# A change to a kernel

A Trainium2 kernel in raw Bass. Each change is traced through the code before it is run; then its result is given, and at the end why.

## The inputs

The reference program's inputs, by name, type and shape:

~~~text
x: float32 [128, 64, 128]
ctx_1024: float32 [128, 64, 128]
mask_Bx1x1xS2_if1: int32 [128, 1, 1, 64]
g_xattn: float32 [2]
g_ffn: float32 [2]
L0_xattn_Wq: float32 [128, 128]
L0_xattn_bq: float32 [128]
L0_xattn_Wk: float32 [128, 128]
L0_xattn_bk: float32 [128]
L0_xattn_Wv: float32 [128, 128]
L0_xattn_bv: float32 [128]
L0_xattn_Wo: float32 [128, 128]
L0_xattn_bo: float32 [128]
L0_ffn_router_w: float32 [8, 128]
L0_ffn_W1: float32 [8, 128, 512]
L0_ffn_b1: float32 [8, 512]
L0_ffn_W2: float32 [8, 512, 128]
L0_ffn_b2: float32 [8, 128]
L1_xattn_Wv: float32 [8, 8]
L1_xattn_Wk: float32 [8, 8]
L1_xattn_Wq: float32 [8, 8]
L1_xattn_Wo: float32 [128, 128]
L1_xattn_bo: float32 [128]
L1_ffn_gate_w: float32 [128, 4]
L1_ffn_gate_b: float32 [4]
L1_ffn_dp_w1: float32 [128, 64]
L1_ffn_dp_b1: float32 [64]
L1_ffn_dp_w2: float32 [64, 1]
L1_ffn_dp_b2: float32 [1]
L1_ffn_ew1: float32 [4, 128, 256]
L1_ffn_eb1: float32 [4, 256]
L1_ffn_ew2: float32 [4, 256, 128]
L1_ffn_eb2: float32 [4, 128]
~~~

## The kernel

This version passes the check below. Parts that the changes do not touch are left out, as marked.

~~~python
import numpy as np
import concourse.bass as bass
from concourse import mybir
from contextlib import ExitStack
F32 = mybir.dt.float32
BF16 = mybir.dt.bfloat16
I32 = mybir.dt.int32
ALU = mybir.AluOpType
ACT = mybir.ActivationFunctionType
AX = mybir.AxisListType.X
P = 128
B, S, DM = 128, 64, 128
H, DK = 16, 8
TOK = B * S
TILES = TOK // P
GROUPS = TILES // 2
GT = 2 * P
VW = 2 * DK + 2
E0, F0 = 8, 512
FB0 = F0 // P
E1, F1 = 4, 256
FB1 = F1 // P
HD1 = DM // 2
ET = 256
NT = 2 * TOK // ET + E0
RE = TOK + ET * (E0 + 1)
EPS = 1e-5
BIG = 3e38
NEG = -1e20
SCALES = (DK ** -0.5, DM ** -0.5)
ROUND = 12582912.0
C_ID, C_TRI, C_IND = 0, 128, 256
C_BLK = 384
C_DESC = C_BLK + 4
C_BASE = C_DESC + E0
C_ROW = C_BASE + E0
C_THR = C_ROW + NT
C_TIE = C_THR + TOK // ET
C_ALL = C_TIE + E1 * E1
# ... lines 40 to 53 left out
def at(u, k, mult=1, add=0, per=2):
    if isinstance(u, int):
        return mult * (per * u + k) + add
    return u * (per * mult) + (mult * k + add)
SETUP = 16 * 20
LOOP0, LOOP1 = 6, GROUPS - 4
def carry(touch, value):
    if not isinstance(value, int):
        touch()
class Group:
    def __init__(self, u, k, layer):
        self.u, self.k, self.layer, self.par = u, k, layer, k % 2
    def plus(self, d):
        return Group(self.u, self.k + d, self.layer)
    def real(self):
        return not isinstance(self.u, int) or 0 <= self.k < GROUPS
    def at(self, mult=1, add=0):
        return at(self.u, self.k, mult, add)
    def count(self, mult=1, add=0):
        return at(self.u, self.k, mult, add + mult * GROUPS * self.layer)
    def half_count(self):
        return self.u * 16 + 16 * (self.k // 2 + 1 + GROUPS // 2 * self.layer)
    def block(self, add=0):
        return self.u + (self.k // 2 + add)
def ln_step(g):
    return at(g.u, g.k, 1, 3 + g.layer * (GROUPS + 4))
def wait(eng, sem, value):
    if not isinstance(value, int) or value > 0:
        eng.wait_ge(sem, value)
def build(nc, A, out):
    with ExitStack() as ctx:
        def sb(name, shape, dt=F32):
            return ctx.enter_context(nc.sbuf_tensor(name, shape, dt))
        def sem(name):
            return ctx.enter_context(nc.semaphore(name))
        ps_s = ctx.enter_context(nc.psum_tensor("ps_s", [P, 4, 512], F32))
        ps_p = ctx.enter_context(nc.psum_tensor("ps_p", [P, 2, 512], F32))
        ps_m = ctx.enter_context(nc.psum_tensor("ps_m", [P, 2, 512], F32))
        x = sb("x", [P, TILES, DM])
        xn3T = sb("xn3T", [P, TOK])
        cst = sb("cst", [P, C_ALL])
        tri = sb("tri", [P, P], BF16)
        ones = sb("ones", [P, P], BF16)
        ind = sb("ind", [2, P], BF16)
        negm = sb("negm", [2, TILES, S], BF16)
        wq = [sb(f"wq{i}", [P, DM]) for i in range(2)]
        wk = [sb(f"wk{i}", [P, DM]) for i in range(2)]
        wv = [sb(f"wv{i}", [P, DM]) for i in range(2)]
        wo = [sb(f"wo{i}", [P, DM]) for i in range(2)]
        bcol = sb("bcol", [P, 3])
        zcol = sb("zcol", [P, 1])
        bo = [sb(f"bo{i}", [P, DM]) for i in range(2)]
        orow = [sb(f"orow{i}", [P, DM]) for i in range(2)]
        gates = sb("gates", [P, 4])
        tg = sb("tg", [P, 4])
        wr0 = sb("wr0", [P, E0])
        wr1 = sb("wr1", [P, E1 + HD1])
        gb1 = sb("gb1", [P, E1])
        db1 = sb("db1", [P, HD1])
        dw2 = sb("dw2", [P, HD1])
# ... lines 114 to 116 left out
        b1a = sb("b1a", [P, E0 * FB0])
        b2a = sb("b2a", [P, E0, DM])
        v1 = sb("v1", [P, E1 * F1])
        v2 = sb("v2", [P, E1 * F1])
        c1 = sb("c1", [P, E1 * FB1])
        c2 = sb("c2", [P, E1, DM])
        ctxg = [sb(f"ctxg{i}", [P, 4, 2, S]) for i in range(2)]
        xn = [sb(f"xn{i}", [P, 2, DM]) for i in range(2)]
        xnT = [sb(f"xnT{i}", [P, GT]) for i in range(2)]
        qT = [sb(f"qT{i}", [P, GT]) for i in range(2)]
        bkb = [sb(f"bkb{i}", [P, 4]) for i in range(2)]
        Kbd = [sb(f"Kbd{i}", [P, 4, 4, S]) for i in range(2)]
        Vbd = [sb(f"Vbd{i}", [P, 4, 8, VW]) for i in range(2)]
        Pr = [sb(f"Pr{i}", [P, 4, 512]) for i in range(2)]
        mx = [sb(f"mx{i}", [P, 4, 8]) for i in range(2)]
        PT = [sb(f"PT{i}", [P, 512]) for i in range(4)]
        rden = sb("rden", [P, 2, 8, 2])
        On = [sb(f"On{i}", [P, 2, DM]) for i in range(2)]
        OT = [sb(f"OT{i}", [P, GT]) for i in range(2)]
        xc = [sb(f"xc{i}", [P, 2, DM]) for i in range(2)]
        xn2 = [sb(f"xn2{i}", [P, 2, DM]) for i in range(2)]
        xn2T = [sb(f"xn2T{i}", [P, GT]) for i in range(2)]
        st, mv, ve, rs = sb("st", [P, 4, 6]), sb("mv", [P, 4, 2]), sb("ve", [P, 4]), sb("rs", [P, 4])
        mhalf, eps4, spare, spare_v = sb("mhalf", [P, 4]), sb("eps4", [P, 4]), sb("spare", [1, 5]), sb("spare_v", [1, 4])
# ... lines 141 to 158 left out
        place = sb("place", [P, TILES // 4, 8], I32)
        d_all = sb("d_all", [P, TILES, E0])
        m2_all = sb("m2_all", [P, TILES])
        xs = sb("xs", [P, 4, DM])
        w_all = sb("w_all", [P, TILES, 2])
        p2 = sb("p2", [P, TILES])
        den = sb("den", [P, TILES])
        cnt = sb("cnt", [P, E0])
        cnti = sb("cnti", [1, E0], I32)
        cge = sb("cge", [P, E0, TOK // ET])
        ntl = sb("ntl", [P, E0])
        nend = sb("nend", [1, E0])
        oneE = sb("oneE", [1, E0])
        jump = sb("jump", [P, E0])
        tge = sb("tge", [1, NT, E0 - 1])
        tjump = sb("tjump", [1, NT, E0 - 1])
        tef = sb("tef", [1, NT])
        trf = sb("trf", [1, NT])
        tei = sb("tei", [1, NT], I32)
        tri_row = sb("tri_row", [1, NT], I32)
        zero = sb("zero", [P, ET])
        def late(col, n):
            return xn3T[:, col:col + n]
        w1s = [late(F0 * i, F0) for i in range(2)]
        w2s = [late(2 * F0 + F0 * i, F0) for i in range(2)]
        hT = [late(4 * F0 + FB0 * ET * i, FB0 * ET).rearrange("p (f t) -> p f t", f=FB0) for i in range(2)]
        EX = 4 * F0 + 2 * FB0 * ET
        xin = [late(EX + ET * i, ET).rearrange("p (t d) -> p t d", t=2) for i in range(4)]
        xinT = [late(EX + 4 * ET + ET * i, ET) for i in range(2)]
        yo = [late(EX + 6 * ET + ET * i, ET).rearrange("p (t d) -> p t d", t=2) for i in range(2)]
        maskn = xn3T[0:2, 0:TILES * S].bitcast(I32).rearrange("b (t k) -> b t k", t=TILES)
# ... lines 190 to 202 left out
        lists = nc.dram_tensor("lists", [E0 * RE, DM], F32, kind="Internal").ap()
        louts = nc.dram_tensor("louts", [NT * ET, DM], F32, kind="Internal").ap()
# ... lines 205 to 209 left out
        kq_bank, v_bank = ps_s[:, 1, :], ps_s[:, 3, :]
# ... lines 211 to 218 left out
        xt_done, kq_done, v_done, s_done, pt_done, pv_done = (sem(n) for n in (
            "xt_done", "kq_done", "v_done", "s_done", "pt_done", "pv_done"))
        ot_done, out_done, xt2_done, lg_done, rk_done = (sem(n) for n in (
            "ot_done", "out_done", "xt2_done", "lg_done", "rk_done"))
        xnT_ready, q_ready, kbd_ready, v_ready = (sem(n) for n in (
            "xnT_ready", "q_ready", "kbd_ready", "v_ready"))
        max_done, sub_done, exp_done, pt_ready = (sem(n) for n in ("max_done", "sub_done", "exp_done", "pt_ready"))
        rec_done, on_ready, ot_ready, xc_ready, x1_ready = (sem(n) for n in (
            "rec_done", "on_ready", "ot_ready", "xc_ready", "x1_ready"))
# ... lines 228 to 231 left out
        cnt_done, cnti_ready, plan_step, plan_ready, zeros_in = (sem(n) for n in (
            "cnt_done", "cnti_ready", "plan_step", "plan_ready", "zeros_in"))
# ... lines 234 to 248 left out
        def jobs(bank, g):
            if bank == 6:
                found = [("OT", g.plus(-2)), ("OUT", g.plus(-2)), ("O1", g.plus(-1))]
                if g.layer == 0 and g.par:
                    found.insert(0, ("RK", g.plus(-4)))
            else:
                found = [("XT", g.plus(1)), ("XT2", g.plus(-3)), ("LG", g.plus(-3)), ("O0", g.plus(-1))]
            return [j for j in found if j[1].real()]
        def bank_free(pe, bank, g, name):
            names = jobs(bank, g)
            i = [n for n, _ in names].index(name)
            before = names[:i]
            for back in range(1, 4):
                before = before or jobs(bank, g.plus(-back))
            if not before:
                return
            last, m = before[-1]
            if last == "RK":
                pe.wait_ge(rank_read, m.block(1))
            else:
                s_, mult, add = drained[last]
                pe.wait_ge(s_, m.count(mult, add))
        def steps(eng, layer, step):
            for s in range(-3, LOOP0):
                step(Group(0, s, layer))
            with eng.Fori(0, (LOOP1 - LOOP0) // 2) as u:
                step(Group(u, LOOP0, layer))
                step(Group(u, LOOP0 + 1, layer))
            for s in range(LOOP1, GROUPS + 5):
                step(Group(0, s, layer))
        def sl(t, n=1):
            return slice(t, t + n) if isinstance(t, int) else bass.ds(t, n)
        block = ctx.enter_context(nc.Block())
        @block.sync
        def _(sp):
# ... lines 284 to 299 left out
            def load_ctx(g):
                wait(sp, v_done, g.count(1, -1))
                sp.dma_start(ctxg[g.par][:, :, :, :].rearrange("p b i k -> p (b i k)"), A["ctxT"][:, sl(g.at(2 * GT), 2 * GT)]).then_inc(ctx_in[g.par], 16)
            def step(g):
                if g.plus(2).real():
# ... lines 305 to 327 left out
            def load_rows(u, k):
                wait(sp, et_done, at(u, k, 1, -3, 4))
                r = sp.value_load(tri_row[0:1, sl(at(u, k, per=4))], min_val=0, max_val=E0 * RE - ET)
                sp.dma_start(xin[k % 4], lists[bass.ds(r, ET), :].rearrange("(t p) d -> p t d", p=P)).then_inc(
                    rows_in[k % 4], 16)
            for k in range(4):
# ... lines 334 to 340 left out
            def store_out(c):
                sp.wait_ge(acc_y, c * (4 * E1) + 4 * E1)
                sp.dma_start(ov[:, sl(c * 4, 4), :], x[:, sl(c * 4, 4), :]).then_inc(out_st, 16)
# ... lines 344 to 347 left out
        def _(pool):
            def touch(i):
                nc.gpsimd.tensor_tensor(spare[:, i:i + 1], spare[:, 4:5], spare[:, 4:5], ALU.add)
            def inverse_deviations(g):
                if g.plus(-2).real():
                    pool.wait_ge(lnf_mv, g.plus(-2).count(2, 2))
                if g.plus(2).real():
                    pool.wait_ge(lnq_mv, g.plus(2).count(2, 2))
                nc.gpsimd.tensor_tensor(ve[:, :], mv[:, :, 1], eps4[:, :], ALU.add).then_inc(ln_ve, 1)
                pool.wait_ge(ln_ve, ln_step(g))
                nc.gpsimd.tensor_tensor(rs[:, :], ve[:, :], mhalf[:, :], ALU.pow).then_inc(ln_rs, 1)
            def rows_plus_constant(g):
                if g.layer == 0:
                    if isinstance(g.u, int) and g.k == 4:
                        pool.wait_ge(x_in1, 16)
                else:
                    pool.wait_ge(comb_done, g.at(2, 2))
                wait(pool, x1_ready, g.count(1, -1))
                nc.gpsimd.tensor_tensor(xc[g.par][:, :, :], x[:, sl(g.at(2), 2), :],
                                        orow[g.layer][:, :].unsqueeze(1).to_broadcast([P, 2, DM]),
                                        ALU.add).then_inc(xc_ready, 1)
            def collect_rows(g):
                pool.wait_ge(xn2_ready, g.count(2, 2))
                wait(pool, scattered, g.block(0) * (16 * 8))
                carry(lambda: touch(2), g.block(0))
                for i in range(2):
                    nc.gpsimd.tensor_copy(xs[:, 2 * i:2 * i + 2, :], xn2[i][:, :, :]).then_inc(xs_ready, 1)
            def scatter(g, slot):
                pool.wait_ge(pos_ready, g.block(1))
                pool.wait_ge(xs_ready, g.block(1) * 2)
                carry(lambda: touch(slot), g.block(1))
                for t in range(4):
                    nc.gpsimd.indirect_dma_start(lists, bass.IndirectOffsetOnAxis(ap=pos[:, slot, t:t + 1], axis=0),
                                                 xs[:, t, :], None).then_inc(scattered, 16)
            def gather(g):
                i = g.par
# ... lines 384 to 397 left out
                def have(d):
                    return g.plus(d).real()
# ... lines 400 to 416 left out
            def store_rows(u, k):
                pool.wait_ge(yo_ready, at(u, k, 1, 1, 4))
                pool.dma_start(louts[sl(at(u, k, ET, 0, 4), ET), :].rearrange("(t p) d -> p t d", p=P),
                               yo[k % 2]).then_inc(rows_out[k % 2], 16)
# ... lines 421 to 428 left out
        def _(act):
            def copy(dst, src, bias=None):
                if bias is None:
                    return nc.scalar.activation(dst, src, ACT.Copy)
                return nc.scalar.activation(dst, src, ACT.Identity, bias=bias)
            def heads_out(g):
                act.wait_ge(ot_done, g.count(1, 1))
                wait(act, out_done, g.count(1, -1))
                copy(OT[g.par][:, :], bank6[:, 0:GT]).then_inc(ot_ready, 1)
            def tokens_in(g):
                act.wait_ge(xt_done, g.count(1, 1))
                wait(act, kq_done, g.count(2, -2))
                copy(xnT[g.par][:, :], bank7[:, 0:GT]).then_inc(xnT_ready, 1)
            def probs_out(g, c):
                act.wait_ge(pt_done, g.count(4, c + 1))
                wait(act, pv_done, g.count(4, c - 3))
                copy(PT[c][:, :], ps_p[:, c % 2, :]).then_inc(pt_ready, 1)
            def exps(g, q):
                act.wait_ge(sub_done, g.count(4, q + 1))
                nc.scalar.activation(Pr[g.par][:, q, :], Pr[g.par][:, q, :], ACT.Exp,
                                     scale=SCALES[g.layer]).then_inc(exp_done, 1)
            def keys_queries(g):
                act.wait_ge(kq_done, g.count(2, 2))
                wait(act, s_done, g.count(4, -4))
                for i in range(4):
                    ins = nc.scalar.activation(Kbd[g.par][:, :, i, :], kq_bank[:, 0:GT].rearrange("p (b k) -> p b k", b=4),
                                               ACT.Identity, bias=bkb[g.layer][:, i:i + 1], scale=blk[:, i:i + 1])
                ins.then_inc(kbd_ready, 1)
                copy(qT[g.par][:, :], kq_bank[:, GT:2 * GT], bcol[:, 0:1] if g.layer == 0 else zcol[:, :]).then_inc(q_ready, 1)
            def tokens2(g):
                act.wait_ge(xt2_done, g.count(1, 1))
                wait(act, lg_done, g.count(1, -1))
                if g.layer == 1:
                    copy(xn3T[:, sl(g.at(GT), GT)], bank7[:, 0:GT])
                copy(xn2T[g.par][:, :], bank7[:, 0:GT]).then_inc(xn2T_ready, 1)
            def step(g):
                def have(d):
                    return g.plus(d).real()
# ... lines 467 to 473 left out
                if have(-2):
                    heads_out(g.plus(-2))
                if have(1):
                    keys_queries(g.plus(1))
                for c in range(4):
                    if have(-1):
                        probs_out(g.plus(-1), c)
                    if have(0) and c in (1, 2):
                        exps(g, 1 + c)
            act.wait_ge(setup_in, SETUP)
            nc.scalar.activation(tg[:, :], gates[:, :], ACT.Tanh).then_inc(tanh_done, 1)
            act.wait_ge(consts_done, 1)
            steps(act, 0, step)
            act.wait_ge(place2, TILES // 4)
            nc.scalar.activation(d_all[:, :, :], d_all[:, :, :], ACT.Exp).then_inc(dexp_done, 1)
            nc.scalar.activation(p2[:, :], m2_all[:, :], ACT.Exp).then_inc(dexp_done, 1)
            def gelu(u, k):
                i = k % 2
                act.wait_ge(w1_ready, at(u, k, 2, 2, 4))
                wait(act, y_done, at(u, k, 1, -1, 4))
                for f in range(FB0):
                    if f % 2 == 0:
                        act.wait_ge(h_done, at(u, k, 2, 1 + f // 2, 4))
                    nc.scalar.activation(hT[i][:, f, :], ps_s[:, 2 * i + f // 2, ET * (f % 2):ET * (f % 2 + 1)],
                                         ACT.Gelu_apprx_tanh, bias=b1s[i][:, f:f + 1]).then_inc(gelu_done, 1)
            for k in range(4):
                gelu(0, k)
            with act.Fori(1, NT // 4) as u:
                for k in range(4):
                    gelu(u, k)
            act.wait_ge(rows_out[0], 16 * (NT // 2))
            act.wait_ge(rows_out[1], 16 * (NT // 2))
            steps(act, 1, step)
            act.wait_ge(ent_step, 2)
            nc.scalar.activation(ent2[:, :], ent2[:, :], ACT.Exp, scale=-1.0).then_inc(ent_act, 1)
            act.wait_ge(gates_step, 2)
            nc.scalar.activation(we[:, :, :], we[:, :, :], ACT.Exp).then_inc(gates_act, 1)
            act.wait_ge(ent_act, 1)
            nc.scalar.activation(ent2[:, :], ent2[:, :], ACT.Ln, bias=1.0).then_inc(ent_act, 1)
            def relu(u, k):
                wait(act, y1_done, u * 4 + (k - 1))
                for f in range(FB1):
                    act.wait_ge(h1_done, u * 8 + (2 * k + f + 1))
                    nc.scalar.activation(hD[k % 2][:, f, :], ps_s[:, (2 * k + f) % 4, :], ACT.Relu,
                                         bias=c1[:, (k % 4) * FB1 + f:(k % 4) * FB1 + f + 1]).then_inc(relu_done, 1)
# ... lines 519 to 524 left out
        def _(dve):
            V = nc.vector
            def touch(i):
                V.memset(spare_v[:, i:i + 1], 0.0)
            def flat(ap):
                return ap.rearrange("p a d -> p (a d)")
            def statistics(g, slot, s_st, s_mv):
                carry(lambda: touch(slot), g.at())
                for j in range(2):
                    V.bn_stats(st[:, slot + j, :], flat(x[:, sl(g.at(2, j)), :])).then_inc(s_st, 1)
                dve.wait_ge(s_st, g.count(2, 2))
                carry(lambda: touch(slot + 1), g.at())
                for j in range(2):
                    V.bn_aggr(mv[:, slot + j, :], st[:, slot + j, :]).then_inc(s_mv, 1)
            def normalise(g, slot, dst, step_, s_out):
                dve.wait_ge(ln_rs, ln_step(step_))
                for j in range(2):
                    V.tensor_scalar(dst[:, j, :], flat(x[:, sl(g.at(2, j)), :]), mv[:, slot + j, 0:1],
                                    rs[:, slot + j:slot + j + 1], ALU.subtract, ALU.mult).then_inc(s_out, 1)
            def statistics_in(g):
                if g.layer == 0:
                    if isinstance(g.u, int) and g.k in (0, 4):
                        dve.wait_ge(x_in0 if g.k == 0 else x_in1, 16)
                else:
                    dve.wait_ge(comb_done, g.at(2, 2))
                wait(dve, xn_ready, g.count(2, 0))
                statistics(g, 2, lnq_st, lnq_mv)
            def normalise_in(g, step_):
                wait(dve, xt_done, g.count(1, -1))
                normalise(g, 2, xn[g.par], step_, xn_ready)
            def statistics_mid(g):
                dve.wait_ge(x1_ready, g.count(1, 1))
                wait(dve, xn2_ready, g.count(2, 0))
                statistics(g, 0, lnf_st, lnf_mv)
            def normalise_mid(g, step_):
                wait(dve, xt2_done, g.count(1, -1))
                if g.layer == 0:
                    wait(dve, xs_ready, g.block(0) * 2)
                normalise(g, 0, xn2[g.par], step_, xn2_ready)
            def residual(g):
                dve.wait_ge(out_done, g.count(1, 1))
                dve.wait_ge(xc_ready, g.count(1, 1))
                V.tensor_tensor(x[:, sl(g.at(2), 2), :], bank6[:, 0:GT].rearrange("p (t d) -> p t d", t=2),
                                xc[g.par][:, :, :], ALU.add).then_inc(x1_ready, 1)
            def less_maximum(g, half):
                def view(ap):
                    return ap.rearrange("p (h k) -> p h k", k=S)
                def maximum(q):
                    dve.wait_ge(s_done, g.count(4, q + 1))
                    V.tensor_reduce(mx[g.par][:, q, :], view(ps_s[:, q, :]), AX, ALU.max).then_inc(max_done, 1)
                def subtract(q):
                    dve.wait_ge(max_done, g.count(4, q + 1))
                    wait(dve, pv_done, g.count(4, -4))
                    V.tensor_tensor(view(Pr[g.par][:, q, :]), view(ps_s[:, q, :]),
                                    mx[g.par][:, q, :].unsqueeze(2).to_broadcast([P, 8, S]),
                                    ALU.subtract).then_inc(sub_done, 1)
                for q in range(2 * half, 2 * half + 2):
                    maximum(q)
                for q in range(2 * half, 2 * half + 2):
                    subtract(q)
            def heads(g, pr):
                o = (bank7, bank6)[pr][:, 0:8 * 2 * VW].rearrange("p (j b c) -> p j b c", j=8, b=2)
                dve.wait_ge(pv_done, g.count(4, 2 * pr + 2))
                for b in range(2):
                    r = slice(S * b, S * b + S)
                    V.reciprocal(rden[r, pr, :, :], o[r, :, b, 2 * DK:VW]).then_inc(rec_done, 1)
                dve.wait_ge(rec_done, g.count(4, 2 * pr + 2))
                wait(dve, ot_done, g.count(1, -1))
                for b in range(2):
                    r = slice(S * b, S * b + S)
                    ins = V.tensor_tensor(On[g.par][r, pr, :].rearrange("p (j h d) -> p j h d", j=8, h=2),
                                          o[r, :, b, 0:2 * DK].rearrange("p j (h d) -> p j h d", h=2),
                                          rden[r, pr, :, :].unsqueeze(3).to_broadcast([S, 8, 2, DK]), ALU.mult)
                ins.then_inc(on_ready, 1)
            def values(g):
                dve.wait_ge(v_done, g.count(1, 1))
                wait(dve, pv_done, g.count(4, -4))
                v = v_bank.rearrange("p (b j c) -> p b j c", b=4, j=8)
                for i in range(2):
                    r = slice(S * i, S * i + S)
                    c = slice(DK * i, DK * i + DK)
                    ins = V.tensor_copy(Vbd[g.par][r, :, :, c], v[r, :, :, c])
                ins.then_inc(v_ready, 1)
            def router_logits(g):
                dve.wait_ge(lg_done, g.count(1, 1))
                V.tensor_copy(lgb[:, 2 * g.par:2 * g.par + 2, :],
                              bank7[:, 0:2 * E0].rearrange("p (t e) -> p t e", t=2)).then_inc(lg_read, 1)
            ROUTE = 15
            def chain(sem_, start):
                n = [0]
                def link(ins):
                    n[0] += 1
                    ins.then_inc(sem_, 1)
                    dve.wait_ge(sem_, start + n[0])
                return link
            def route_tops(g):
                link = chain(route, g.block(0) * ROUTE)
                desc4 = desc.unsqueeze(1).to_broadcast([P, 4, E0])
                def b4(ap):
                    return ap.unsqueeze(2).to_broadcast([P, 4, E0])
# ... lines 625 to 636 left out
                V.tensor_tensor(hotb[:, :, :], hot[:, 0, :, :], hot[:, 1, :, :], ALU.add).then_inc(hot_ready, 1)
                V.tensor_reduce(hsum[:, :], hot[:, :, :, :].rearrange("p s t e -> p e (s t)"), AX, ALU.add).then_inc(route, 1)
                V.tensor_copy(d_all[:, sl(g.block(0) * 4, 4), :], dlt[:, :, :])
                V.tensor_copy(m2_all[:, sl(g.block(0) * 4, 4)], m2[:, :]).then_inc(place2, 1)
            def route_places(g):
                dve.wait_ge(rk_done, g.block(1))
                V.tensor_tensor(rank[:, :, :], bank6[:, 0:4 * E0].rearrange("p (t e) -> p t e", t=4),
                                base.unsqueeze(1).to_broadcast([P, 4, E0]), ALU.add).then_inc(rank_read, 1)
                dve.wait_ge(route, g.block(0) * ROUTE + 12)
                V.tensor_tensor(seen[:, :], seen[:, :], hsum[:, :], ALU.add).then_inc(route, 1)
# ... lines 647 to 652 left out
                V.tensor_copy(seenb[:, :], seen[:, :]).then_inc(seen_ready, 1)
                V.tensor_reduce(posf[:, :, :], rsel[:, :, :, :], AX, ALU.add).then_inc(route, 1)
                dve.wait_ge(route, g.block(0) * ROUTE + 15)
                wait(dve, scattered, g.block(0) * (16 * 8))
                V.tensor_copy(pos[:, :, :], posf[:, :, :]).then_inc(pos_ready, 1)
                V.tensor_copy(pos_all[:, sl(g.block(0)), :], posf[:, :, :].rearrange("p (b s) t -> p b (s t)", b=1))
            def gate_logits(g):
                lg = bank7[:, 0:2 * (E1 + HD1)].rearrange("p (t e) -> p t e", t=2)
                dve.wait_ge(lg_done, g.count(1, 1))
                V.tensor_tensor(gl[:, sl(g.at(2), 2), :], lg[:, :, 0:E1],
                                gb1[:, :].unsqueeze(1).to_broadcast([P, 2, E1]), ALU.add)
                V.tensor_tensor(t1[:, :, :], lg[:, :, E1:], db1[:, :].unsqueeze(1).to_broadcast([P, 2, HD1]),
                                ALU.add).then_inc(lg_read, 1)
                dve.wait_ge(lg_read, g.count(1, 1))
                V.scalar_tensor_tensor(t2[:, :, :], t1[:, :, :], 0.0, dw2[:, :].unsqueeze(1).to_broadcast([P, 2, HD1]),
                                       ALU.max, ALU.mult).then_inc(gate_step, 1)
                dve.wait_ge(gate_step, g.at(2, 1))
                V.tensor_reduce(z_all[:, sl(g.at(2), 2)], t2[:, :, :], AX, ALU.add).then_inc(gate_step, 1)
            def combine(g):
                dve.wait_ge(gathered[g.par], g.u * 64 + 64 * (g.k // 2 + 1))
                for s_ in range(2):
                    for t in range(2):
                        tile = flat(x[:, sl(g.at(2, t)), :])
                        V.scalar_tensor_tensor(tile, ysb[g.par][:, s_, t, :], flat(w_all[:, sl(g.at(2, t)), s_:s_ + 1]), tile,
                                               ALU.mult, ALU.add).then_inc((comb_step, comb_done)[s_], 1)
                    if s_ == 0:
                        dve.wait_ge(comb_step, g.at(2, 2))
            def step(g):
                def have(d):
                    return g.plus(d).real()
# ... lines 683 to 696 left out
                if have(2):
                    statistics_in(g.plus(2))
                if g.layer == 0 and g.par == 0 and have(-3):
                    route_tops(g.plus(-3))
                if have(-1):
                    heads(g.plus(-1), 0)
                if have(-2):
                    normalise_mid(g.plus(-2), g)
                if have(2):
                    normalise_in(g.plus(2), g)
                if have(1):
                    values(g.plus(1))
                if have(-1):
                    heads(g.plus(-1), 1)
            for i in range(2):
                V.memset(Vbd[i][:, :, :, :], 0.0)
            V.memset(ones[:, :], 1.0)
            V.memset(zcol[:, :], 0.0)
            V.memset(mhalf[:, :], -0.5)
            V.memset(eps4[:, :], EPS)
            V.memset(mv[:, :, :], 1.0)
            V.memset(bkb[1][:, :], 0.0)
            V.memset(spare[:, :], 0.0)
            V.memset(zero[:, :], 0.0)
            V.memset(seen[:, :], 0.0)
            V.memset(seenb[:, :], 0.0)
            V.memset(oneE[:, :], 1.0).then_inc(plan_step, 1)
            dve.wait_ge(plan_step, 1)
            for i in range(2):
                V.memset(Vbd[i][0:S, :, :, 2 * DK:2 * DK + 1], 1.0)
                V.memset(Vbd[i][S:P, :, :, 2 * DK + 1:VW], 1.0)
            dve.wait_ge(setup_in, SETUP)
            V.tensor_scalar(bkb[0][:, :], blk, bcol[:, 1:2], None, ALU.mult)
# ... lines 730 to 733 left out
            for i in range(2):
                V.tensor_scalar(wo[i][:, :], wo[i][:, :], tg[:, i:i + 1], None, ALU.mult).then_inc(wo_scaled, 1)
            V.tensor_scalar(orow[1][:, :], bo[1][:, :], tg[:, 1:2], None, ALU.mult).then_inc(orow_done, 1)
            dve.wait_ge(bv_done, 1)
            V.scalar_tensor_tensor(orow[0][:, :], bo[0][:, :], tg[:, 0:1], bank6[:, 0:DM],
                                   ALU.mult, ALU.add).then_inc(orow_done, 1)
            steps(dve, 0, step)
            link = chain(plan_step, 1)
            dve.wait_ge(cnt_done, 1)
            link(V.tensor_copy(cnt[:, :], bank6[:, 0:E0]))
            V.tensor_copy(cnti[:, :], cnt[0:1, :]).then_inc(cnti_ready, 1)
            link(V.tensor_tensor(cge[:, :, :], cnt[:, :].unsqueeze(2).to_broadcast([P, E0, TOK // ET]),
                                 cst[:, C_THR:C_THR + TOK // ET].unsqueeze(1).to_broadcast([P, E0, TOK // ET]), ALU.is_gt))
            link(V.tensor_reduce(ntl[:, :], cge[:, :, :], AX, ALU.add))
            link(V.tensor_tensor_scan(nend[:, :], oneE[:, :], ntl[0:1, :], 0.0, ALU.mult, ALU.add))
            link(V.tensor_scalar(nend[:, :], nend[:, :], float(ET), None, ALU.mult))
            link(V.tensor_scalar(jump[:, :], ntl[:, :], -float(ET), float(RE), ALU.mult, ALU.add))
            rows = cst[0:1, C_ROW:C_ROW + NT]
            link(V.tensor_tensor(tge[:, :, :], rows.unsqueeze(2).to_broadcast([1, NT, E0 - 1]),
                                 nend[:, 0:E0 - 1].unsqueeze(1).to_broadcast([1, NT, E0 - 1]), ALU.is_ge))
            link(V.tensor_tensor(tjump[:, :, :], tge[:, :, :],
                                 jump[0:1, 0:E0 - 1].unsqueeze(1).to_broadcast([1, NT, E0 - 1]), ALU.mult))
            link(V.tensor_reduce(tef[:, :], tge[:, :, :], AX, ALU.add))
            link(V.tensor_reduce(trf[:, :], tjump[:, :, :], AX, ALU.add))
            link(V.tensor_tensor(trf[:, :], trf[:, :], rows, ALU.add))
            link(V.tensor_copy(tei[:, :], tef[:, :]))
            V.tensor_copy(tri_row[:, :], trf[:, :]).then_inc(plan_ready, 1)
            link = chain(move_step, 0)
            link(V.tensor_copy(place[:, :, :], pos_all[:, :, :]))
            for e in range(1, E0):
                link(V.tensor_scalar(moved[:, :, :], pos_all[:, :, :], float(e * RE), jump[:, e - 1:e], ALU.is_ge, ALU.mult))
                link(V.tensor_tensor(place[:, :, :], place[:, :, :], moved[:, :, :], ALU.subtract))
            V.tensor_copy(place[:, :, :], place[:, :, :]).then_inc(place_ready, 1)
            link = chain(w_step, 0)
            dve.wait_ge(dexp_done, 2)
            link(V.tensor_reduce(den[:, :], d_all[:, :, :], AX, ALU.add))
            link(V.reciprocal(ent[:, :], den[:, :]))
            link(V.tensor_tensor(p2[:, :], p2[:, :], ent[:, :], ALU.mult))
# ... lines 772 to 775 left out
            def expert_of(u, k):
                return dve.value_load(tei[0:1, sl(at(u, k, per=4))], min_val=0, max_val=E0 - 1)
            def stage_w1(u, k):
                i = k % 2
                e = expert_of(u, k)
                wait(dve, gelu_done, at(u, k, FB0, -FB0, 4))
                V.tensor_copy(w1s[i], w1a[:, bass.ds(e * F0, F0)]).then_inc(w1_ready, 1)
                V.tensor_copy(b1s[i][:, :], b1a[:, bass.ds(e * FB0, FB0)]).then_inc(w1_ready, 1)
            def stage_w2(u, k):
                e = expert_of(u, k)
                wait(dve, y_done, at(u, k, 1, -1, 4))
                V.tensor_copy(w2s[k % 2], w2a[:, bass.ds(e * F0, F0)]).then_inc(w2_ready, 1)
            def rows_turned(u, k):
                dve.wait_ge(et_done, at(u, k, 1, 1, 4))
                wait(dve, h_done, at(u, k, 2, -2, 4))
                V.tensor_copy(xinT[k % 2], ps_p[:, k % 2, 0:ET]).then_inc(xinT_ready, 1)
            def rows_made(u, k):
                i = k % 2
                e = expert_of(u, k)
                dve.wait_ge(y_done, at(u, k, 1, 1, 4))
                wait(dve, rows_out[i], u * 32 + 16 * (k // 2))
                V.tensor_tensor(yo[i], ps_m[:, i, 0:ET].rearrange("p (t d) -> p t d", t=2),
                                b2a[:, bass.ds(e, 1), :].to_broadcast([P, 2, DM]), ALU.add).then_inc(yo_ready, 1)
            def tile_step(u, k, first=False, more=True):
                if more:
                    stage_w1(u, k + 1)
                    rows_turned(u, k + 1)
                if not first:
                    rows_made(u, k - 1)
                if more:
                    stage_w2(u, k + 1)
# ... lines 807 to 824 left out
            def be(ap):
                return ap.unsqueeze(2).to_broadcast([P, TILES, E1])
# ... lines 827 to 849 left out
            link(V.tensor_tensor(we[:, :, :], we[:, :, :], be(gmx[:, :]), ALU.mult))
            V.tensor_scalar(we[:, :, :], we[:, :, :], tg[:, 3:4], None, ALU.mult).then_inc(gates_ready, 1)
            dve.wait_ge(gates_ready, 1)
            def add_expert(u, e):
                wait(dve, acc_y, u * 16 + 4 * e)
                for t in range(4):
                    tile = flat(x[:, sl(u * 4 + t), :])
                    V.scalar_tensor_tensor(tile, c2[:, e, :], flat(we[:, sl(u * 4 + t), e:e + 1]), tile,
                                           ALU.mult, ALU.add).then_inc(acc_b, 1)
                dve.wait_ge(y1_done, u * 4 + (e + 1))
                for t in range(4):
                    tile = flat(x[:, sl(u * 4 + t), :])
                    dve.wait_ge(acc_b, u * 16 + (4 * e + t + 1))
                    V.scalar_tensor_tensor(tile, ps_p[:, e % 2, DM * t:DM * (t + 1)], flat(we[:, sl(u * 4 + t), e:e + 1]), tile,
                                           ALU.mult, ALU.add).then_inc(acc_y, 1)
# ... lines 865 to 868 left out
        def _(pe):
            mm, turn = nc.tensor.matmul, nc.tensor.transpose
            def heads_turned(g):
                bank_free(pe, 6, g.plus(2), "OT")
                pe.wait_ge(on_ready, g.count(2, 2))
                for t in range(2):
                    ins = turn(bank6[:, P * t:P * t + P], On[g.par][:, t, :], ident)
                ins.then_inc(ot_done, 1)
            def scores(g, half):
                if half == 0:
                    pe.wait_ge(kbd_ready, g.count(1, 1))
                    pe.wait_ge(q_ready, g.count(1, 1))
                else:
                    pe.wait_ge(v_ready, g.count(1, 1))
                banks = (2 * half, 2 * half + 1)
                if g.layer == 1:
                    carry(lambda: mm(ps_s[:, banks[0], 0:1], ones[:, :], ones[:, 0:1], start=True, stop=True,
                                     skip_group_check=True), g.at())
                    for q in banks:
                        mm(ps_s[:, q, :].rearrange("p (t h k) -> p t h k", t=2, h=4), ind[:, :],
                           negm[:, sl(g.at(2), 2), :].unsqueeze(2).to_broadcast([2, 2, 4, S]),
                           start=True, stop=False, skip_group_check=True)
                for b in range(4):
                    for q in banks:
                        r = slice(32 * q, 32 * q + 32)
                        ins = mm(ps_s[S * (b % 2):S * (b % 2) + S, q, GT * (b // 2):GT * (b // 2) + GT],
                                 qT[g.par][r, S * b:S * b + S],
                                 Kbd[g.par][r, :, :, :].rearrange("p b h k -> p b (h k)")[:, b, :],
                                 start=(g.layer == 0), stop=True, skip_group_check=True)
                        if b == 3:
                            ins.then_inc(s_done, 1)
            def tokens_turned(g):
                bank_free(pe, 7, g.plus(-1), "XT")
                pe.wait_ge(xn_ready, g.count(2, 2))
                for t in range(2):
                    ins = turn(bank7[:, P * t:P * t + P], xn[g.par][:, t, :], ident)
                ins.then_inc(xt_done, 1)
            def project_out(g):
                bank_free(pe, 6, g.plus(2), "OUT")
                pe.wait_ge(ot_ready, g.count(1, 1))
                for t in range(2):
                    ins = mm(bank6[:, P * t:P * t + P], OT[g.par][:, P * t:P * t + P], wo[g.layer][:, :], start=True, stop=True)
                ins.then_inc(out_done, 1)
            def probs_turned(g, c):
                pr, half = c // 2, c % 2
                pe.wait_ge(exp_done, g.count(4, 2 * half + 2))
                wait(pe, pt_ready, g.count(4, c - 1))
                for i in range(4):
                    j = 4 * half + i
                    col = GT * pr + P * (j % 2)
                    ins = turn(ps_p[:, c % 2, P * i:P * i + P], Pr[g.par][:, j // 2, col:col + P], ident)
                ins.then_inc(pt_done, 1)
            def probs_by_values(g, c):
                pr, half = c // 2, c % 2
                if half == 0:
                    bank_free(pe, 6 if pr else 7, g.plus(1), f"O{pr}")
                pe.wait_ge(pt_ready, g.count(4, c + 1))
                pe.wait_ge(v_ready, g.count(1, 1))
                for i in range(4):
                    j = 4 * half + i
                    ins = mm((bank7, bank6)[pr][:, 2 * VW * j:2 * VW * (j + 1)].rearrange("p (b c) -> p b c", b=2),
                             PT[c][:, P * i:P * i + P], Vbd[g.par][:, 2 * pr:2 * pr + 2, j, :], start=True, stop=True)
                ins.then_inc(pv_done, 1)
            def keys_queries(g):
                wait(pe, sub_done, g.count(4, -2))
                pe.wait_ge(ctx_in[g.par], g.half_count())
                mm(kq_bank[:, 0:GT], wk[g.layer][:, :], ctxg[g.par][:, :, 0, :], start=True, stop=True).then_inc(kq_done, 1)
                pe.wait_ge(xnT_ready, g.count(1, 1))
                mm(kq_bank[:, GT:2 * GT], wq[g.layer][:, :], xnT[g.par][:, :], start=True, stop=True).then_inc(kq_done, 1)
            def values(g):
                wait(pe, sub_done, g.count(4, 0))
                for b in range(4):
                    ins = mm(v_bank[:, P * b:P * b + P],
                             ctxg[g.par][:, b, :, :].rearrange("p i k -> p (i k)"), wv[g.layer][:, :],
                             start=True, stop=True)
                ins.then_inc(v_done, 1)
            def tokens2_turned(g):
                bank_free(pe, 7, g.plus(3), "XT2")
                pe.wait_ge(xn2_ready, g.count(2, 2))
                for t in range(2):
                    ins = turn(bank7[:, P * t:P * t + P], xn2[g.par][:, t, :], ident)
                ins.then_inc(xt2_done, 1)
            def logits(g):
                bank_free(pe, 7, g.plus(3), "LG")
                pe.wait_ge(xn2T_ready, g.count(1, 1))
                w = (wr0, wr1)[g.layer]
                n = w.shape[1]
                for t in range(2):
                    ins = mm(bank7[:, n * t:n * t + n], xn2T[g.par][:, P * t:P * t + P], w[:, :], start=True, stop=True)
                ins.then_inc(lg_done, 1)
            def ranks(g):
                bank_free(pe, 6, g.plus(4), "RK")
                pe.wait_ge(hot_ready, g.block(1))
                wait(pe, seen_ready, g.block(0))
                o = bank6[:, 0:4 * E0].rearrange("p (t e) -> p t e", t=4)
                mm(o, tri[:, :], hotb[:, :, :], start=True, stop=False, skip_group_check=True)
                for i in range(1, 4):
                    mm(o[:, i:, :], ones[:, :], hotb[:, 0:4 - i, :], start=False, stop=False, skip_group_check=True)
                mm(o, ones[:, :], seenb[:, :].unsqueeze(1).to_broadcast([P, 4, E0]), start=False, stop=True,
                   skip_group_check=True).then_inc(rk_done, 1)
            def step(g):
                def have(d):
                    return g.plus(d).real()
# ... lines 972 to 1003 left out
            pe.wait_ge(wo_scaled, 2)
            mm(bank6[:, 0:DM], bcol[:, 2:3].to_broadcast([P, P]), wo[0][:, :], start=True, stop=True).then_inc(bv_done, 1)
            pe.wait_ge(orow_done, 2)
            pe.wait_ge(consts_done, 1)
# ... lines 1008 to 1010 left out
            def rows_turned(u, k):
                i = k % 2
                pe.wait_ge(rows_in[k % 4], u * 16 + 16 * (k // 4 + 1))
                wait(pe, xinT_ready, at(u, k, 1, -1, 4))
                for t in range(2):
                    ins = turn(ps_p[:, i, P * t:P * t + P], xin[k % 4][:, t, :], ident)
                ins.then_inc(et_done, 1)
            def hidden(u, k):
                i = k % 2
                pe.wait_ge(w1_ready, at(u, k, 2, 2, 4))
                pe.wait_ge(xinT_ready, at(u, k, 1, 1, 4))
                wait(pe, gelu_done, at(u, k, FB0, -FB0, 4))
                for f in range(FB0):
                    ins = mm(ps_s[:, 2 * i + f // 2, ET * (f % 2):ET * (f % 2 + 1)], w1s[i][:, P * f:P * f + P], xinT[i],
                             start=True, stop=True)
                    if f % 2:
                        ins.then_inc(h_done, 1)
            def rows_made(u, k):
                i = k % 2
                pe.wait_ge(w2_ready, at(u, k, 1, 1, 4))
                pe.wait_ge(gelu_done, at(u, k, FB0, FB0, 4))
                wait(pe, yo_ready, at(u, k, 1, -1, 4))
                for t in range(2):
                    for f in range(FB0):
                        ins = mm(ps_m[:, i, P * t:P * t + P], hT[i][:, f, P * t:P * t + P], w2s[i][:, P * f:P * f + P],
                                 start=(f == 0), stop=(f == FB0 - 1))
                ins.then_inc(y_done, 1)
            def tile_step(u, k):
                pe_first = isinstance(u, int)
                if not pe_first or k + 1 < NT:
                    rows_turned(u, k + 1)
                if not pe_first or 0 <= k < NT:
                    hidden(u, k)
                if not pe_first or k >= 1:
                    rows_made(u, k - 1)
# ... lines 1046 to 1056 left out
            def hidden1(u, k):
                e = k % E1
                for f in range(FB1):
                    n = 2 * k + f
                    wait(pe, relu_done, u * 8 + (n - 3))
                    mm(ps_s[:, n % 4, :], v1[:, F1 * e + P * f:F1 * e + P * f + P],
                       xn3T[:, sl(u * 512 + 512 * (k // E1), 512)], start=True, stop=True).then_inc(h1_done, 1)
            def rows1(u, k):
                e = k % E1
                pe.wait_ge(relu_done, u * 8 + (2 * k + 2))
                wait(pe, acc_y, u * 16 + 4 * (k - 1))
                for t in range(4):
                    for f in range(FB1):
                        c = (e * FB1 + f) * P
                        ins = mm(ps_p[:, k % 2, P * t:P * t + P], hD[k % 2][:, f, P * t:P * t + P], v2[:, c:c + P],
                                 start=(f == 0), stop=(f == FB1 - 1))
                ins.then_inc(y1_done, 1)
# ... lines 1074 to 1087 left out
def kernel(**inputs):
# ... lines 1089 to 1091 left out
    def blocks(w):
        d = np.zeros((DM, DM), np.float32)
        for h in range(H):
            d[h * DK:(h + 1) * DK, h * DK:(h + 1) * DK] = w.T
        return d
# ... lines 1097 to 1118 left out
    ins = {n: nc.dram_tensor(f"in_{n}", v.shape, mybir.dt.from_np(v.dtype), kind="ExternalInput").ap()
           for n, v in arrays.items()}
    out = nc.dram_tensor("out", (TOK, DM), F32, kind="ExternalOutput").ap()
# ... lines 1122 to 1125 left out
~~~

## The check

Each version is built for the chip and then run in the instruction-level simulator with its race detector on. The run must end, and the outputs must be finite and agree with the reference within bounds. A version can fail by a data race, a semaphore race, a deadlock, NaN or inf, wrong values, a read of memory that it has not written, or a refusal by the build. The simulator fills memory that was never written with NaN and refuses most reads of bytes that still belong to an earlier tile.

## Change 1, to the kernel above

~~~diff
--- before.py
+++ after.py
@@ -101,7 +101,6 @@
         wv = [sb(f"wv{i}", [P, DM]) for i in range(2)]
         wo = [sb(f"wo{i}", [P, DM]) for i in range(2)]
         bcol = sb("bcol", [P, 3])
-        zcol = sb("zcol", [P, 1])
         bo = [sb(f"bo{i}", [P, DM]) for i in range(2)]
         orow = [sb(f"orow{i}", [P, DM]) for i in range(2)]
         gates = sb("gates", [P, 4])
@@ -123,7 +122,7 @@
         ctxg = [sb(f"ctxg{i}", [P, 4, 2, S]) for i in range(2)]
         xn = [sb(f"xn{i}", [P, 2, DM]) for i in range(2)]
         xnT = [sb(f"xnT{i}", [P, GT]) for i in range(2)]
-        qT = [sb(f"qT{i}", [P, GT]) for i in range(2)]
+        qT = [sb(f"qT{i}", [P, 4, GT]) for i in range(2)]
         bkb = [sb(f"bkb{i}", [P, 4]) for i in range(2)]
         Kbd = [sb(f"Kbd{i}", [P, 4, 4, S]) for i in range(2)]
         Vbd = [sb(f"Vbd{i}", [P, 4, 8, VW]) for i in range(2)]
@@ -165,13 +164,12 @@
         den = sb("den", [P, TILES])
         cnt = sb("cnt", [P, E0])
         cnti = sb("cnti", [1, E0], I32)
-        cge = sb("cge", [P, E0, TOK // ET])
         ntl = sb("ntl", [P, E0])
         nend = sb("nend", [1, E0])
         oneE = sb("oneE", [1, E0])
         jump = sb("jump", [P, E0])
-        tge = sb("tge", [1, NT, E0 - 1])
-        tjump = sb("tjump", [1, NT, E0 - 1])
+        cge = Pr[0][:, 2, 0:E0 * TOK // ET].rearrange("p (e n) -> p e n", e=E0)
+        tge, tjump = (Pr[0][0:1, i, 0:NT * (E0 - 1)].rearrange("p (n e) -> p n e", e=E0 - 1) for i in range(2))
         tef = sb("tef", [1, NT])
         trf = sb("trf", [1, NT])
         tei = sb("tei", [1, NT], I32)
@@ -454,7 +452,19 @@
                     ins = nc.scalar.activation(Kbd[g.par][:, :, i, :], kq_bank[:, 0:GT].rearrange("p (b k) -> p b k", b=4),
                                                ACT.Identity, bias=bkb[g.layer][:, i:i + 1], scale=blk[:, i:i + 1])
                 ins.then_inc(kbd_ready, 1)
-                copy(qT[g.par][:, :], kq_bank[:, GT:2 * GT], bcol[:, 0:1] if g.layer == 0 else zcol[:, :]).then_inc(q_ready, 1)
+                for q in range(4):
+                    r = slice(32 * q, 32 * q + 32)
+                    ins = copy(qT[g.par][r, q, :], kq_bank[r, GT:2 * GT], bcol[r, 0:1] if g.layer == 0 else None)
+                ins.then_inc(q_ready, 1)
+            def values(g):
+                act.wait_ge(v_done, g.count(1, 1))
+                wait(act, pv_done, g.count(4, -4))
+                v = v_bank.rearrange("p (b j c) -> p b j c", b=4, j=8)
+                for i in range(2):
+                    r = slice(S * i, S * i + S)
+                    c = slice(DK * i, DK * i + DK)
+                    ins = copy(Vbd[g.par][r, :, :, c], v[r, :, :, c])
+                ins.then_inc(v_ready, 1)
             def tokens2(g):
                 act.wait_ge(xt2_done, g.count(1, 1))
                 wait(act, lg_done, g.count(1, -1))
@@ -480,9 +490,12 @@
                         probs_out(g.plus(-1), c)
                     if have(0) and c in (1, 2):
                         exps(g, 1 + c)
+                    if have(1) and c == 2:
+                        values(g.plus(1))
             act.wait_ge(setup_in, SETUP)
             nc.scalar.activation(tg[:, :], gates[:, :], ACT.Tanh).then_inc(tanh_done, 1)
             act.wait_ge(consts_done, 1)
+            act.wait_ge(plan_step, 1)
             steps(act, 0, step)
             act.wait_ge(place2, TILES // 4)
             nc.scalar.activation(d_all[:, :, :], d_all[:, :, :], ACT.Exp).then_inc(dexp_done, 1)
@@ -585,10 +598,8 @@
             def heads(g, pr):
                 o = (bank7, bank6)[pr][:, 0:8 * 2 * VW].rearrange("p (j b c) -> p j b c", j=8, b=2)
                 dve.wait_ge(pv_done, g.count(4, 2 * pr + 2))
-                for b in range(2):
-                    r = slice(S * b, S * b + S)
-                    V.reciprocal(rden[r, pr, :, :], o[r, :, b, 2 * DK:VW]).then_inc(rec_done, 1)
-                dve.wait_ge(rec_done, g.count(4, 2 * pr + 2))
+                V.reciprocal(rden[:, pr, :, :], o[:, :, 0, 2 * DK:VW]).then_inc(rec_done, 1)
+                dve.wait_ge(rec_done, g.count(2, pr + 1))
                 wait(dve, ot_done, g.count(1, -1))
                 for b in range(2):
                     r = slice(S * b, S * b + S)
@@ -596,15 +607,6 @@
                                           o[r, :, b, 0:2 * DK].rearrange("p j (h d) -> p j h d", h=2),
                                           rden[r, pr, :, :].unsqueeze(3).to_broadcast([S, 8, 2, DK]), ALU.mult)
                 ins.then_inc(on_ready, 1)
-            def values(g):
-                dve.wait_ge(v_done, g.count(1, 1))
-                wait(dve, pv_done, g.count(4, -4))
-                v = v_bank.rearrange("p (b j c) -> p b j c", b=4, j=8)
-                for i in range(2):
-                    r = slice(S * i, S * i + S)
-                    c = slice(DK * i, DK * i + DK)
-                    ins = V.tensor_copy(Vbd[g.par][r, :, :, c], v[r, :, :, c])
-                ins.then_inc(v_ready, 1)
             def router_logits(g):
                 dve.wait_ge(lg_done, g.count(1, 1))
                 V.tensor_copy(lgb[:, 2 * g.par:2 * g.par + 2, :],
@@ -704,14 +706,12 @@
                     normalise_mid(g.plus(-2), g)
                 if have(2):
                     normalise_in(g.plus(2), g)
-                if have(1):
-                    values(g.plus(1))
                 if have(-1):
                     heads(g.plus(-1), 1)
             for i in range(2):
                 V.memset(Vbd[i][:, :, :, :], 0.0)
+                V.memset(qT[i][:, :, :], 0.0)
             V.memset(ones[:, :], 1.0)
-            V.memset(zcol[:, :], 0.0)
             V.memset(mhalf[:, :], -0.5)
             V.memset(eps4[:, :], EPS)
             V.memset(mv[:, :, :], 1.0)
@@ -742,19 +742,19 @@
             dve.wait_ge(cnt_done, 1)
             link(V.tensor_copy(cnt[:, :], bank6[:, 0:E0]))
             V.tensor_copy(cnti[:, :], cnt[0:1, :]).then_inc(cnti_ready, 1)
-            link(V.tensor_tensor(cge[:, :, :], cnt[:, :].unsqueeze(2).to_broadcast([P, E0, TOK // ET]),
+            link(V.tensor_tensor(cge, cnt[:, :].unsqueeze(2).to_broadcast([P, E0, TOK // ET]),
                                  cst[:, C_THR:C_THR + TOK // ET].unsqueeze(1).to_broadcast([P, E0, TOK // ET]), ALU.is_gt))
-            link(V.tensor_reduce(ntl[:, :], cge[:, :, :], AX, ALU.add))
+            link(V.tensor_reduce(ntl[:, :], cge, AX, ALU.add))
             link(V.tensor_tensor_scan(nend[:, :], oneE[:, :], ntl[0:1, :], 0.0, ALU.mult, ALU.add))
             link(V.tensor_scalar(nend[:, :], nend[:, :], float(ET), None, ALU.mult))
             link(V.tensor_scalar(jump[:, :], ntl[:, :], -float(ET), float(RE), ALU.mult, ALU.add))
             rows = cst[0:1, C_ROW:C_ROW + NT]
-            link(V.tensor_tensor(tge[:, :, :], rows.unsqueeze(2).to_broadcast([1, NT, E0 - 1]),
+            link(V.tensor_tensor(tge, rows.unsqueeze(2).to_broadcast([1, NT, E0 - 1]),
                                  nend[:, 0:E0 - 1].unsqueeze(1).to_broadcast([1, NT, E0 - 1]), ALU.is_ge))
-            link(V.tensor_tensor(tjump[:, :, :], tge[:, :, :],
+            link(V.tensor_tensor(tjump, tge,
                                  jump[0:1, 0:E0 - 1].unsqueeze(1).to_broadcast([1, NT, E0 - 1]), ALU.mult))
-            link(V.tensor_reduce(tef[:, :], tge[:, :, :], AX, ALU.add))
-            link(V.tensor_reduce(trf[:, :], tjump[:, :, :], AX, ALU.add))
+            link(V.tensor_reduce(tef[:, :], tge, AX, ALU.add))
+            link(V.tensor_reduce(trf[:, :], tjump, AX, ALU.add))
             link(V.tensor_tensor(trf[:, :], trf[:, :], rows, ALU.add))
             link(V.tensor_copy(tei[:, :], tef[:, :]))
             V.tensor_copy(tri_row[:, :], trf[:, :]).then_inc(plan_ready, 1)
@@ -888,15 +888,12 @@
                         mm(ps_s[:, q, :].rearrange("p (t h k) -> p t h k", t=2, h=4), ind[:, :],
                            negm[:, sl(g.at(2), 2), :].unsqueeze(2).to_broadcast([2, 2, 4, S]),
                            start=True, stop=False, skip_group_check=True)
-                for b in range(4):
-                    for q in banks:
-                        r = slice(32 * q, 32 * q + 32)
+                for q in banks:
+                    for b in range(4):
                         ins = mm(ps_s[S * (b % 2):S * (b % 2) + S, q, GT * (b // 2):GT * (b // 2) + GT],
-                                 qT[g.par][r, S * b:S * b + S],
-                                 Kbd[g.par][r, :, :, :].rearrange("p b h k -> p b (h k)")[:, b, :],
+                                 qT[g.par][:, q, S * b:S * b + S], Kbd[g.par][:, b, :, :].rearrange("p h k -> p (h k)"),
                                  start=(g.layer == 0), stop=True, skip_group_check=True)
-                        if b == 3:
-                            ins.then_inc(s_done, 1)
+                    ins.then_inc(s_done, 1)
             def tokens_turned(g):
                 bank_free(pe, 7, g.plus(-1), "XT")
                 pe.wait_ge(xn_ready, g.count(2, 2))
~~~

### Trace

1. Hunks in diff order.
 - `zcol` is removed.
 - `qT` grows from `[P, GT]` to `[P, 4, GT]` (two buffers).
 - `cge`, `tge`, `tjump` become views of `Pr[0]`.
 - ACT `keys_queries` writes four quadrant pieces of `qT`.
 - A new ACT `values` writes `Vbd` from `v_bank` (bank 3 of `ps_s`) and increments `v_ready`.
 - ACT `step` calls `values(g.plus(1))` at c == 2.
 - ACT waits `plan_step` ≥ 1 before the first `steps`.
 - DVE `heads` does one reciprocal per half; the `rec_done` target becomes `g.count(2, pr + 1)`.
 - DVE `values` and its call go.
 - DVE setup adds a `qT` memset and drops the `zcol` one.
 - The planning chain uses the views without slices.
 - PE `scores` loops q outside b, with 128-row operands.

2. Space. `qT` grows by 2 × 3 × 256 × 4 = 6144 bytes per partition. `cge` was 8 × 32 × 4 = 1024 bytes. NT = 2 × 8192 / 256 + 8 = 72, so `tge` and `tjump` were 72 × 7 × 4 = 2016 bytes each. Together with `zcol`, about 5 KiB is returned and net growth is near 1 KiB. Some allocations are left out, so no total can be formed.

3. The views: do they fit and are they free? `cge` needs 256 of the 512 columns of `Pr[0][:, 2]`; `tge` and `tjump` need 504 of 512 in slots 0 and 1. They are written after `dve.wait_ge(cnt_done, 1)`, after all of DVE's layer-0 steps. The last readers of `Pr[0]` are the PE turns of group 62. DVE's `heads` for that group waited on `pv_done`, whose matmuls wait on `pt_ready`, which follows `pt_done` of those turns. That orders the reuse. Layer 1's first `Pr[0]` write is by DVE itself, after the chained reads. Closed.

4. `qT` contents. The memset of both buffers precedes `V.memset(oneE[:, :], 1.0).then_inc(plan_step, 1)` on DVE, and ACT now waits `plan_step` ≥ 1 before its copies. The Trainium skill states that VectorE's queue is strict FIFO, so that increment stands behind the memsets. Each copy writes partitions 32q..32q+31 of slot q, from PSUM to SBUF at quadrant starts. Slot q is zero elsewhere. Layer 1 takes `ACT.Copy` with no bias, which equals adding the old zero column. No printed use of `zcol` is left.

5. `scores`. Does contracting 128 rows give the same sums? `Kbd` is written on all partitions by four activations and is finite. Rows outside quadrant q meet zeros of `qT[:, q, :]`, so the result equals the 32-row product. In layer 0 each of four b writes bank q with start=True; b = 2 clears bits of quadrants that b = 0 wrote, but the Trainium skill states that only bits are cleared, not data, and nothing accumulates later. In layer 1 the `negm` matmul opens each bank and start=False adds on disjoint areas. `s_done` still rises once per bank, in q order. Values hold.

6. `heads`. Reading only b = 0 looks suspicious for partitions 64..127. Column 2·DK + i of the product sums the probabilities over the keys of half i. The memsets put 1.0 into those columns for every b (`Vbd[i][0:S, :, :, 2 * DK:2 * DK + 1]` and its partner). The denominator therefore does not depend on b. `rec_done` rises once per half: for group 0 the targets are 1 and 2, for group 1 they are 3 and 4. Consistent. Whether the left-out `drained` table uses `rec_done` cannot be seen.

7. The ones in `Vbd` are set after `plan_step` 1, and `v_ready` now comes from ACT. Is PE still ordered behind them? PE waits `wo_scaled` ≥ 2 and `orow_done` ≥ 2, both incremented by later DVE instructions, before its steps. ACT's columns 0..15 are disjoint from columns 16 and 17. Ordered.

8. `plan_step` on ACT: DVE is the only printed incrementer, its first increment gives 1, and the chain only raises it further. The wait has one meaning.

9. Now the moved `values` on ACT's in-order stream. In step g the loop reads: `probs_out(g.plus(-1), c)`, then `exps(g, 1 + c)` for c in (1, 2), then `values(g.plus(1))` at c == 2. Issue order is therefore probs_out(g−1, 0), (g−1, 1), exps(g, 2), (g−1, 2), exps(g, 3), values(g+1), and only then probs_out(g−1, 3). What does `values(g+1)` wait for? `wait(act, pv_done, g.count(4, -4))` with index g+1 gives 4(g+1) − 4 = 4g.

10. Meaning of 4g. `pv_done` rises once at the end of each `probs_by_values(g, c)`, four per group. A value of 4g means groups 0..g−1 are wholly finished, the last being `probs_by_values(g-1, 3)`. That is the right guard for `Vbd[(g+1) % 2]`, which group g−1 uses. On PE that call has `pe.wait_ge(pt_ready, g.count(4, c + 1))`, which for group g−1, c = 3 is 4(g−1) + 4 = 4g.

11. Who raises `pt_ready` to 4g? Its only printed increment is in ACT's `probs_out`, one per call. At `values(g+1)` ACT has issued probs_out(g−1, 0..2), so `pt_ready` stands at 4(g−1) + 3 = 4g − 1. The missing increment is probs_out(g−1, 3), which ACT issues after `values`.

12. First trips by number.
 - Step −1: `have(-1)` is false, and values(0) has target −4, skipped by `wait`.
 - Step 0: values(1) has target 0, skipped.
 - Step 1: values(2) has target 4. probs_out(0, 0), (0, 1), (0, 2) bring `pt_ready` to 3, so `pv_done` can reach at most 3. `probs_by_values(0, 3)` needs `pt_ready` ≥ 4, which needs probs_out(0, 3) at c = 3, behind the blocked wait.

 ACT waits on PE and PE waits on ACT. A middle trip, g = 10, repeats it: target 40, `pt_ready` 39.

13. Could the left-out PE `step` order rescue it? No: the `pt_ready` wait is inside `probs_by_values`, whatever place the call takes. If PE instead issues `values(2)` late, ACT stalls on `v_done` at the same point. The old code ran this wait on DVE, whose queue does not carry probs_out, so ACT could go on to c = 3.

14. Weighing. Data, views, denominators and matmul operands hold on the printed lines. The wait cycle of steps 9 to 12 is met in step 1 of layer 0 on every schedule, ahead of any output. The forecast is a hang: ACT at `pv_done` ≥ 4 and PE short of `pt_ready` = 4.

Verdict before the run: it deadlocks (chance of passing: 3 in 100).

### Result

The version deadlocked.

~~~text
DeadlockException: Deadlock detected!
simulate(): machine quiescent with 13 timeline(s) still parked — deadlock:
  Core 0: ACT waits for PE, PE waits for ACT.
  The program has branches, so an instruction said to be still to come may never run.
  Core 0: ACT is stuck at I-1369 (Activation, kernel.py:430): pv_done (Sem125) is 3 and must be >= 4. PE I-6139 (Matmult, kernel.py:926) would add 1, but comes 4 instructions after I-6135, where PE is stuck; 92 more instructions would add to it.
  Core 0: PE is stuck at I-6135 (EventSemaphore, just before kernel.py:926): pt_ready (Sem138) is 3 and must be >= 4. ACT I-1372 (Activation, kernel.py:430) would add 1, but comes 2 instructions after I-1369, where ACT is stuck; 92 more ins
~~~

## Trying a fix

Steps 9 to 12 found this fault: ACT is parked in `values(2)` on `pv_done` 3 of 4, PE before `probs_by_values(0, 3)` on `pt_ready` 3 of 4. The copy I-1372 is `probs_out(0, 3)`, so `values` must follow it. The ACT line's tail is cut.

~~~diff
--- before.py
+++ after.py
@@ -491,5 +491,5 @@
                     if have(0) and c in (1, 2):
                         exps(g, 1 + c)
-                    if have(1) and c == 2:
+                    if have(1) and c == 3:
                         values(g.plus(1))
             act.wait_ge(setup_in, SETUP)
~~~

At c == 3 `probs_out(g-1, 3)` is issued first, so `pt_ready` can reach 4g, and PE can raise `pv_done` to 4g before `values(g+1)` needs it. No count or space changes. The risk is the left-out PE order: `values(g+1)` must not stand behind work needing ACT's next step. The `sub_done` target 4g + 4 is already met by `exps(g, 3)`, so that is unlikely. A hidden race or a left-out `rec_done` use remains possible. Chance of passing: 85 in 100.

The patched version passed the check.

The pass confirms that this order ends, without a race and with values in bounds; the patched version was not run on a chip. The patch cures the fault and keeps `values` on ACT. It gives up no order that could run: wherever a `probs_out(g-1, 3)` is issued, `values(g+1)` cannot pass its wait ahead of it. The PE order named as a risk in the forecast rested on left-out lines. Moving `values` back to DVE would also break the cycle, but would undo that part of the change. The text of the try misnames the cut line: the message line whose tail is cut is the one that begins "PE is stuck", and the ACT line is whole.

## Why change 1 failed

The rule that decides the case comes from the code and the message: on an in-order stream, a wait must not stand ahead of the instruction that leads to its own target. In the kernel before the change the same wait stood on DVE, whose stream carries no `probs_out`. The Trainium skill's page on PSUM calls ScalarE's queue strict FIFO, so a chip would be expected to hang too (not run).

The trace in hindsight. The trace's forecast was right, and steps 9 to 12 decided it: the issue order, the target 4g and `pt_ready` at 4g − 1.

Step 3 is false in one number: "PE turns of group 62". TILES is 8192 / 128 = 64 and GROUPS is 32, so the last group that uses `Pr[0]` in layer 0 is 30. The ordering argument through `pv_done` holds for group 30 as well.

The closings of steps 3 to 8 (views, `qT`, `scores`, `heads`, `Vbd` ones, `plan_step`) agree with the pass of the patched version, which keeps those lines, though no run tested any of them alone. Step 6 left the unseen `drained` table open and step 13 the unseen PE `step`; neither carries the finding.

To carry over. When a block with a semaphore wait moves to another engine's in-order stream, check whether the work that leads to that semaphore's target needs an instruction which the new engine issues later. Run the first trip whose target is above zero by hand.
